# A change to a kernel

A Trainium2 kernel in raw Bass. Each change is traced through the code before it is run; then its result is given, and at the end why.

## The inputs

From the reference program:

~~~python
kernel_name = 'mk_seq_preln_d1_jaxref_r8_7f64cf'
_drawn_inputs = setup_inputs
def setup_inputs(seed: int=0):
    np.random.seed(seed)
    _w = jnp.asarray
    def _L0_attn_setup():
        import jax, jax.numpy as jnp
        import numpy as np
        B, S, D, H = (2, 256, 256, 16)
        HD = D // H
        def _alibi_slopes(num_heads):
            ratio = 2.0 ** (-8.0 / num_heads)
            return ratio ** jnp.arange(1, num_heads + 1, dtype=jnp.float32)
        key = jax.random.key(seed)
        ks = jax.random.split(key, 9)
        sd = 1.0 / np.sqrt(D)
        inp = {'x': jax.random.normal(ks[0], (B, S, D), dtype=jnp.float32)}
        for i, name in enumerate(['Wq', 'Wk', 'Wv', 'Wo']):
            inp[name] = jax.random.normal(ks[1 + i], (D, D), dtype=jnp.float32) * sd
        for i, name in enumerate(['bq', 'bk', 'bv', 'bo']):
            inp[name] = jax.random.normal(ks[5 + i], (D,), dtype=jnp.float32) * 0.02
        return inp
    _L0_attn_in = _L0_attn_setup()
    def _L0_ffn_setup():
        import jax, jax.numpy as jnp
        import numpy as np
        EPS = 1e-08
        def _quantize(w):
            gamma = jnp.mean(jnp.abs(w))
            return jnp.clip(jnp.round(w / (gamma + EPS)), -1.0, 1.0)
        def _bitlinear(x, w):
            return jnp.matmul(x, _quantize(w).T)
        key = jax.random.key(seed)
        k1, k2, k3, k4 = jax.random.split(key, 4)
        d, h = (256, 704)
        x = jax.random.normal(k1, (4, 256, d), dtype=jnp.float32)
        w1 = jax.random.normal(k2, (h, d), dtype=jnp.float32)
        w2 = jax.random.normal(k3, (h, d), dtype=jnp.float32)
        w3 = jax.random.normal(k4, (d, h), dtype=jnp.float32)
        return {'x': x, 'w1': w1, 'w2': w2, 'w3': w3}
    _L0_ffn_in = _L0_ffn_setup()
    _d = {'L0_attn_x': _L0_attn_in['x'], 'L0_attn_Wq': _L0_attn_in['Wq'], 'L0_attn_bq': _L0_attn_in['bq'], 'L0_attn_Wk': _L0_attn_in['Wk'], 'L0_attn_bk': _L0_attn_in['bk'], 'L0_attn_Wv': _L0_attn_in['Wv'], 'L0_attn_bv': _L0_attn_in['bv'], 'L0_attn_Wo': _L0_attn_in['Wo'], 'L0_attn_bo': _L0_attn_in['bo'], 'L0_ffn_w1': _L0_ffn_in['w1'], 'L0_ffn_w2': _L0_ffn_in['w2'], 'L0_ffn_w3': _L0_ffn_in['w3']}
    _x0 = _d['L0_attn_x']
    _d['L0_attn_x'] = jax.random.normal(jax.random.fold_in(jax.random.key(seed), 1), (1, 2048, 256), dtype=_x0.dtype)
    del _x0
    return _d
def setup_inputs(seed=0):
    import zlib
    import numpy as np
    out = dict(_drawn_inputs(seed))
    spreads = {}
    factors = {'L0_attn_bq': 6.572, 'L0_attn_bk': 8.0}
    for name, (base, spread) in spreads.items():
        noise = np.random.default_rng([zlib.crc32(name.encode()), seed]).standard_normal(out[name].shape)
        drawn = base * np.exp(spread * noise) if base else spread * noise
        out[name] = jnp.asarray(drawn.astype(out[name].dtype))
    for name, factor in factors.items():
        out[name] = (out[name] * factor).astype(out[name].dtype)
    return out
~~~

## The kernel

This version passes the check below. Parts that the changes do not touch are left out, as marked.

~~~python
import concourse.bass as bass
from concourse import mybir
from contextlib import ExitStack
def preln_layer(nc, x, Wq, bq, Wk, bk, Wv, bv, Wo, bo, w1, w2, w3, alibi, out):
    F32, F32R, BF16 = mybir.dt.float32, mybir.dt.float32r, mybir.dt.bfloat16
    ALU = mybir.AluOpType
    ACT = mybir.ActivationFunctionType
    AX = mybir.AxisListType
    _, T, D = x.shape
    FH = w1.shape[0]
    H = 16
    HD = D // H
    P = 128
    CH = 512
    NCH = T // CH
    TPC = CH // P
    G = 4
    NHG = H // G
    KT = D // P
    FT = (FH + P - 1) // P
    FROWS = [min(P, FH - i * P) for i in range(FT)]
    HALF = CH // 2
    EPS = 1e-5
    QEPS = 1e-8
    NEG = -3.0e38
    VW = HD + 1
    R_ALIBI = 4 * HD
    R_MAX = 96
    R_END = R_MAX + 2
    KSLOTS, QSLOTS, PSLOTS = 8, 3, 6
    SBANKS, MBANKS = 3, 3
    K_DMAS, Q_DMAS, PART_DMAS = 2, 3, 2 * (P // (G * HD))
    units = [(c, hg) for c in range(NCH) for hg in range(NHG)]
    NU = len(units)
    n_steps = [TPC * (c + 1) for c, _ in units]
    first_step = [sum(n_steps[:u]) for u in range(NU + 1)]
    NS = first_step[NU]
    phase0 = [first_step[c * NHG] for c in range(NCH)] + [NS]
    steps = [(u, j) for u in range(NU) for j in range(n_steps[u])]
    piece0 = [sum(units[v][0] + 1 for v in range(u)) for u in range(NU + 1)]
    pieces = [(u, i) for u in range(NU) for i in range(units[u][0] + 1)]
    def n_turns(u):
        return G * TPC * (units[u][0] + 1)
    def turn_of(u, k):
        return k // (G * TPC), k // TPC % G, k % TPC
    def swap_step(u):
        v = u - 1
        return first_step[u] - (2 if n_steps[v] > TPC else 1)
    def turns_start(u):
        s0 = swap_step(u - 1) if u >= 2 else 0
        c, hg = units[u]
        return max(s0, phase0[c - 1] + 12) if hg == 0 and c >= 1 else s0
    step_turns = [[] for _ in range(NS)]
    step_swap = [None] * NS
    for u in range(1, NU):
        a, b = turns_start(u), swap_step(u)
        for s in range(a, b):
            step_turns[s] += [(u, k) for k in range(n_turns(u) * (s - a) // (b - a),
                                                     n_turns(u) * (s - a + 1) // (b - a))]
        step_swap[b] = u
    def early(s):
        return (3 * len(step_turns[s]) + 3) // 4
    bank_use = [("turn", 0, k) for k in range(n_turns(0))] + [("swap", 0)]
    for s in range(NS):
        e = early(s)
        bank_use += [("turn", *use) for use in step_turns[s][:e]]
        bank_use += [("swap", step_swap[s])] if step_swap[s] else []
        bank_use += [("turn", *use) for use in step_turns[s][e:]]
    use_no = {x: i for i, x in enumerate(bank_use)}
    turns_to = [0]
    for use in bank_use:
        turns_to.append(turns_to[-1] + (use[0] == "turn"))
    def pre_groups(c):
        return ([("xT", c, k) for k in range(KT)] + [("k", c, m) for m in range(KT)]
                + [("q", c, m) for m in range(KT)] + [("v", c, i) for i in range(TPC // 2)])
    weight_groups = [("w", i, k) for i in range(3) for k in range(2)]
    def post_groups(c):
        up = [[("up", c, h, m) for m in range(FT)] for h in range(2)]
        return ([("wo", c, 0), ("wo", c, 1), None, None, ("x2T", c, 0)] + up[0]
                + [("x2T", c, 1), ("down", c, 0), up[1][0], ("back", c, 0)] + up[1][1:]
                + [None, ("down", c, 1), None, ("back", c, 1)])
    side = [None] * NS
    for c in range(NCH):
        lst = pre_groups(c + 1) if c + 1 < NCH else [None] * len(pre_groups(0))
        lst = lst + (weight_groups if c == 0 else post_groups(c - 1))
        for i, g in enumerate(lst):
            side[phase0[c] + i] = g
    head_groups = pre_groups(0) + [("gamma",)]
    tail_groups = [g for g in post_groups(NCH - 1) if g]
    order = head_groups + [g for g in side if g] + tail_groups
    number = {g: i for i, g in enumerate(order)}
    READS_LAST = {"gamma": "v", "xT": "a", "k": "a", "q": "a", "v": "v", "w": "v", "wo": "v",
                  "x2T": "v", "up": "v", "down": "a", "back": "v"}
    NHEAD, NTAIL0 = len(head_groups), len(order) - len(tail_groups)
    bank_of, prev_user, emptied = [], [], []
    last = {}
    for i, g in enumerate(order):
        b = i % (1 + SBANKS) if i < NHEAD else (i - NTAIL0) % (1 + SBANKS) if i >= NTAIL0 else 0
        bank_of.append(b)
        prev_user.append(last.get(b))
# ... lines 101 to 103 left out
    LN_AT = {0: 10, 1: 20, 2: -9, 3: -9}
# ... lines 105 to 110 left out
    parts = nc.dram_tensor("parts", (2, NCH, NHG, 2, HD, G, CH), F32, kind="Internal").ap()
    alibi_parts = nc.dram_tensor("alibi_parts", (2, H, T), F32, kind="Internal").ap()
    rden_dram = nc.dram_tensor("rden_dram", (NCH, H, CH), F32, kind="Internal").ap()
    ctx_dram = nc.dram_tensor("ctx_dram", (NCH, NHG, G, 32, CH), F32, kind="Internal").ap()
    es = ExitStack()
    with es:
        def sb(name, shape, dt=F32):
            return es.enter_context(nc.sbuf_tensor(name, shape, dt))
        def sem(name):
            return es.enter_context(nc.semaphore(name))
# ... lines 121 to 124 left out
        xin = sb("xin", [P, TPC, D])
# ... lines 126 to 135 left out
        xn2 = work[:, 1024:2048].rearrange("p (t n) -> p t n", t=TPC)
        x1 = work[:, 2048:3072].rearrange("p (t n) -> p t n", t=TPC)
# ... lines 138 to 151 left out
        x2T = sb("x2T", [P, 2, KT, HALF], F32R)
# ... lines 153 to 158 left out
        bv_b, bo_b = sb("bv_b", [P, D]), sb("bo_b", [P, D])
# ... lines 160 to 166 left out
        rstd = sb("rstd", [P, TPC])
        pm = sb("pm", [P, 2, G * TPC, NCH])
        nm = sb("nm", [P, G * TPC])
        dens = sb("dens", [P, H * CH // P])
        mT = sb("mT", [G * TPC, 2, P])
        pS = es.enter_context(nc.psum_tensor("pS", [P, SBANKS, CH], F32))
        pO = es.enter_context(nc.psum_tensor("pO", [P, CH], F32))
        pM = es.enter_context(nc.psum_tensor("pM", [P, MBANKS, CH], F32))
        pW = es.enter_context(nc.psum_tensor("pW", [P, CH], F32))
        def bank(g):
            b = bank_of[number[g]]
            return pW[:, :] if b == 0 else pS[:, b - 1, :]
        x_in = sem("x_in")
        w_in = sem("w_in")
        raw_in = sem("raw_in")
        al_in = sem("al_in")
        al_out = sem("al_out")
        x1_in = sem("x1_in")
        const_ok = sem("const_ok")
        pad_ok = sem("pad_ok")
        rows_ok = sem("rows_ok")
        k_rows = sem("k_rows")
        q_rows = sem("q_rows")
        vself = sem("vself")
        pself = sem("pself")
# ... lines 192 to 194 left out
        xn2_ok = sem("xn2_ok")
# ... lines 196 to 199 left out
        side_v = sem("side_v")
# ... lines 201 to 218 left out
        rden_out = sem("rden_out")
        ctx_ok = sem("ctx_ok")
        xb_ok = sem("xb_ok")
        hid_ok = sem("hid_ok")
        lo_ok = sem("lo_ok")
        out_done = sem("out_done")
        print("SBUF left", nc.sbuf_bytes_remaining)
        block = es.enter_context(nc.Block())
        def diag(u, j):
            return max(0, j - TPC * units[u][0]) * P
        def is_diag(u, j):
            return j >= TPC * units[u][0]
        def max_bank(x):
            return pM[:, use_no[x] % MBANKS, :]
        def need_max_bank(eng, x):
            i = use_no[x] - MBANKS
            if i >= 0 and bank_use[i][0] == "turn":
                eng.wait_ge(max_free, turns_to[i + 1])
            elif i >= 0:
                eng.wait_ge(mT_ok, bank_use[i][1] + 1)
        def need_side(eng, g):
            eng.wait_ge(side_ready, number[g] + 1)
        def need_empty(eng, g):
            e, n = emptied[number[g]]
            eng.wait_ge(side_a if e == "a" else side_v, n)
        @block.sync
        def _(sp):
            def load_x(c):
                if c >= 1:
                    need_side(sp, ("xT", c - 1, KT - 1))
                sp.dma_start(xin[:, :, :], x[0, c * CH:(c + 1) * CH, :].rearrange("(t p) d -> p t d", p=P))\
                    .then_inc(x_in, 16)
            def load_x1(c):
                if c >= 1:
                    need_empty(sp, ("back", c - 1, 1))
                else:
                    need_side(sp, weight_groups[-1])
                sp.dma_start(x1, x[0, c * CH:(c + 1) * CH, :].rearrange("(t p) d -> p t d", p=P))\
                    .then_inc(x1_in, 16)
            def store_parts(g):
                i = split_no[g]
                w = 0 if g[0] == "q" else 1
                sp.wait_ge(split_ok, i + 1)
                for part in range(2):
                    for a in range(P // (G * HD)):
                        sp.dma_start(parts[w, g[1], g[2] * (P // (G * HD)) + a, part, :, :, :]
                                     .rearrange("d h n -> h d n"),
                                     qk_hl[a * G * HD:(a + 1) * G * HD, i % 2, part, :])\
                            .then_inc(parts_out[i % 2], 16)
            def parts_there(c):
                for i in range(2):
                    n = sum(split_no[g] % 2 == i for g in splits if g[1] <= c)
                    sp.wait_ge(parts_out[i], PART_DMAS * 16 * n)
# ... lines 272 to 301 left out
            def load_m(v):
                sp.wait_ge(mT_ok, v + 1)
                for part in range(2):
                    sp.dma_start(qst[R_MAX + part:R_MAX + part + 1, v % QSLOTS, :, :].bitcast(F32)
                                 .rearrange("o h (t n) -> o (h t) n", n=P),
                                 mT[:, part, :]).then_inc(m_in, 16)
            def store_ctx(u):
                sp.wait_ge(ctx_saved, u + 1)
                c, hg = units[u]
                sp.dma_start(ctx_dram[c, hg, :, :, :].rearrange("h r n -> (h r) n"), ctx_raw[:, :])\
                    .then_inc(ctx_out, 16)
            def load_ctx(c):
                sp.wait_ge(ctx_out, 16 * NHG * (c + 1))
                need_side(sp, ("x2T", c - 1, 1) if c >= 1 else weight_groups[-1])
                by_head = ctx_dram[c, :, :, :, :].rearrange("g h r n -> (g h) r n")
                sp.dma_start(dens[:, :], by_head[:, HD, :].rearrange("h (i n) -> h i n", i=P // H))\
                    .then_inc(den_in, 16)
                for m in range(KT):
                    sp.dma_start(ctx_c[:, m, :], by_head[m * P // HD:(m + 1) * P // HD, 0:HD, :])\
                        .then_inc(ctx_in, 16)
            def spread_rden(c):
                sp.wait_ge(rden_ok, c + 1)
                sp.dma_start(rden_dram[c, :, :].rearrange("h (i n) -> (h i) n", i=P // H), dens[:, :])\
                    .then_inc(rden_out, 16)
                sp.wait_ge(rden_out, 16 * (c + 1))
                for m in range(KT):
                    rows = rden_dram[c, m * P // HD:(m + 1) * P // HD, :].rearrange("h (a n) -> h a n", a=1)
                    sp.dma_start(den_c[:, m, :], rows.to_broadcast([P // HD, HD, CH])).then_inc(ctx_in, 16)
            def store_out(c, h):
                need_empty(sp, ("back", c, h))
                t0 = c * CH + h * HALF
                sp.dma_start(out[0, t0:t0 + HALF, :].rearrange("(t p) d -> p t d", p=P), fin)\
                    .then_inc(out_done, 16)
            load_x(0)
# ... lines 336 to 345 left out
            FF = (FT - 1) * P
# ... lines 347 to 381 left out
            for s, (u, j) in enumerate(steps):
# ... lines 383 to 393 left out
                if step_swap[s]:
                    load_m(step_swap[s])
                if j == 0 and u >= 1:
                    store_ctx(u - 1)
                if ph == 1 and c >= 1:
                    load_ctx(c - 1)
                    load_x1(c - 1)
                if ph == 3 and c + 2 < NCH:
                    load_x(c + 2)
                if ph == 4 and c >= 1:
                    spread_rden(c - 1)
            store_ctx(NU - 1)
            load_ctx(NCH - 1)
            load_x1(NCH - 1)
            spread_rden(NCH - 1)
            for h in range(2):
                store_out(NCH - 1, h)
            sp.wait_ge(out_done, 16 * 2 * NCH)
        @block.gpsimd
        def _(pool):
            chain = [0]
            def link(ins):
                chain[0] += 1
                ins.then_inc(pself, 1)
                pool.wait_ge(pself, chain[0])
            link(nc.gpsimd.memset(mhalf[:, :], -0.5))
            for i in range(2):
                ins = nc.gpsimd.memset(w_rows[i][FROWS[FT - 1]:P, FT - 1, :], 0.0)
            ins.then_inc(pad_ok, 1)
            pool.wait_ge(pad_ok, 1)
            link(nc.gpsimd.memset(ident[:, :], 0.0))
            link(nc.gpsimd.affine_select(out=ident[:, :], in_=ident[:, :], compare_op=ALU.not_equal, fill=1.0,
# ... lines 426 to 431 left out
            link(nc.gpsimd.affine_select(out=maskb[:, :], in_=maskb[:, :], compare_op=ALU.is_ge, fill=NEG,
                                         base=0, pattern=[[1, P]], channel_multiplier=-1))
            nc.gpsimd.memset(ones, 1.0).then_inc(const_ok, 1)
            pool.wait_ge(const_ok, 1)
            def power(n):
                pool.wait_ge(var_ok, n)
                nc.gpsimd.tensor_tensor(rstd[:, :], ve[:, :], mhalf[:, :], ALU.pow).then_inc(rstd_ok, 1)
                pool.wait_ge(rstd_ok, n)
            def add_bo(c):
                pool.wait_ge(x1_in, 16 * (c + 1))
                for t in range(TPC):
                    ins = nc.gpsimd.tensor_tensor(x1[:, t, :], x1[:, t, :], bo_b[:, :], ALU.add)
                    ins.then_inc(xb_ok, 1)
                    pool.wait_ge(xb_ok, TPC * c + t + 1)
            def lo_part(g):
                i, m, rows = up_no[g], g[3], FROWS[g[3]]
                pool.wait_ge(hid_ok, i + 1)
                nc.gpsimd.tensor_tensor(hT[0:rows, 1, m, :], hid[0:rows, i % 2, :],
                                        hT[0:rows, 0, m, :].bitcast(F32), ALU.subtract).then_inc(lo_ok, 1)
                pool.wait_ge(lo_ok, i + 1)
            def key_rows(n):
                nc.gpsimd.memset(kst[R_ALIBI:R_END, n, :, :].bitcast(F32), 1.0).then_inc(k_rows, 1)
                pool.wait_ge(k_rows, n + 1)
            def query_rows(n):
                link(nc.gpsimd.memset(qst[R_ALIBI:R_MAX, n, :, :].bitcast(F32), 0.0))
                nc.gpsimd.memset(qst[R_ALIBI:R_ALIBI + 2, n, :, :].bitcast(F32), 1.0).then_inc(q_rows, 1)
                pool.wait_ge(q_rows, n + 1)
            def split_lo(g):
                i = split_no[g]
                need_empty(pool, g)
                hi, lo = qk_hl[:, i % 2, 0, :], qk_hl[:, i % 2, 1, :]
                nc.gpsimd.tensor_tensor(lo.bitcast(F32R), qk_f[:, :], hi, ALU.subtract).then_inc(split_ok, 1)
                pool.wait_ge(split_ok, i + 1)
            key_rows(0)
            power(1)
# ... lines 467 to 474 left out
            for n in range(2, KSLOTS):
                key_rows(n)
            powers = 2
            pool.wait_ge(w_in, 128)
            for s, (u, j) in enumerate(steps):
                c = units[u][0]
                ph = s - phase0[c]
                g = side[s - 1] if s else None
                if g and g[0] in "kq":
                    split_lo(g)
                if g and g[0] == "up":
                    lo_part(g)
                if ph == 2 and c >= 1:
                    add_bo(c - 1)
                if (ph == 11 and c >= 1) or (ph == LN_AT[c] + 1):
                    powers += 1
                    power(powers)
            add_bo(NCH - 1)
            power(powers + 1)
            for g in tail_groups:
                if g[0] == "up":
                    lo_part(g)
        @block.scalar
        def _(act):
            def side_op(g):
                kind = g[0]
                if kind == "xT":
                    need_side(act, g)
                    if g[1] >= 1:
                        need_side(act, ("v", g[1] - 1, 1))
                    nc.scalar.activation(xnT[:, g[2], :], bank(g), ACT.Copy).then_inc(side_a, 1)
                elif kind in "kq":
                    need_side(act, g)
                    i = split_no[g]
                    if i >= 1:
                        act.wait_ge(split_ok, i)
                    if i >= 2:
                        act.wait_ge(parts_out[i % 2], PART_DMAS * 16 * (i // 2))
                    b, sc = (bias_k, 1.0) if kind == "k" else (bias_q, HD ** -0.5)
                    nc.scalar.activation(qk_f[:, :], bank(g), ACT.Identity, bias=b[:, g[2]:g[2] + 1], scale=sc)
                    nc.scalar.activation(qk_hl[:, i % 2, 0, :].bitcast(F32R), bank(g), ACT.Identity,
                                         bias=b[:, g[2]:g[2] + 1], scale=sc).then_inc(side_a, 1)
                elif kind == "x2T":
                    need_side(act, g)
                    if g[2] == 1 or g[1] >= 1:
                        need_side(act, ("up", g[1] - 1 + g[2], 1 - g[2], FT - 1))
                    nc.scalar.activation(x2T[:, 0, :, :], bank(g).rearrange("p (k n) -> p k n", k=KT), ACT.Copy)\
                        .then_inc(half_a, 1)
                elif kind == "up":
                    i, rows = up_no[g], FROWS[g[3]]
                    need_side(act, g)
                    if i >= 2:
                        act.wait_ge(hid_ok, i - 1)
                    nc.scalar.activation(th[0:rows, i % 2, :], bank(g)[0:rows, 0:HALF], ACT.Tanh, scale=0.5)\
                        .then_inc(half_a, 1)
                elif kind == "down":
                    need_side(act, g)
                    if g[2] == 1 or g[1] >= 1:
                        need_side(act, ("back", g[1] - 1 + g[2], 1 - g[2]))
                    nc.scalar.activation(yT, bank(g).rearrange("p (m n) -> p m n", m=KT), ACT.Copy, scale=0.5)\
                        .then_inc(side_a, 1)
            def exps(s, h):
                u, j = steps[s]
                n = G * s + h
                q0 = diag(u, j)
                act.wait_ge(scores_ready, n + 1)
                if n >= PSLOTS:
                    act.wait_ge(pv_done, n - PSLOTS + 1)
                if n == 0:
                    act.wait_ge(tern_ok, 3)
                nc.scalar.activation(probs[:, n % PSLOTS, q0:CH], pS[:, n % SBANKS, q0:CH], ACT.Exp)\
                    .then_inc(probs_ready, 1)
            def save_ctx(u):
                act.wait_ge(pv_done, G * first_step[u + 1])
                if u >= 1:
                    act.wait_ge(ctx_out, 16 * u)
                nc.scalar.activation(ctx_raw[:, :], pO[:, :], ACT.Copy).then_inc(ctx_saved, 1)
# ... lines 552 to 559 left out
                wr = w_rows[i].rearrange("p t n -> p (t n)")
                nc.scalar.activation(tern[i], wr, ACT.Abs, accum_out=wsum[:, i:i + 1])\
                    .then_inc(wsum_ok, 1)
            for s, (u, j) in enumerate(steps):
                for h in range(G):
                    exps(s, h)
                    if h == 0 and s and side[s - 1]:
                        side_op(side[s - 1])
                if j == 0 and u >= 1:
                    save_ctx(u - 1)
            save_ctx(NU - 1)
            for g in tail_groups:
                side_op(g)
        @block.tensor
        def _(pe):
            def side_group(g):
                kind = g[0]
                if prev_user[number[g]] is not None:
# ... lines 578 to 618 left out
                elif kind == "x2T":
                    pe.wait_ge(xn2_ok, g[1] + 1)
                    for k in range(KT):
                        for i in range(2):
# ... lines 623 to 648 left out
            def max_turn(u, k):
                i, h, t = turn_of(u, k)
                c = units[u][0]
                if k == 0:
                    pe.wait_ge(q_in[u % QSLOTS], Q_DMAS * 16 * (u // QSLOTS + 1))
                n = piece0[u] + i
                if h == 0 and t == 0:
                    pe.wait_ge(k_in[n % KSLOTS], K_DMAS * 16 * (n // KSLOTS + 1))
                x = ("turn", u, k)
                need_max_bank(pe, x)
                N = CH if i < c else (t + 1) * P
                pe.matmul(max_bank(x)[:, 0:N], qst[0:R_MAX, u % QSLOTS, h, t * P:(t + 1) * P],
                          kst[0:R_MAX, n % KSLOTS, h, 0:N], start=True, stop=True).then_inc(max_ready, 1)
            def swap_max(u):
                x = ("swap", u)
                need_max_bank(pe, x)
                pe.wait_ge(nm_ok, u + 1)
                pe.transpose(max_bank(x)[0:G * TPC, 0:P], nm[:, :], ident[:, :]).then_inc(max_ready, 1)
            def scores(s, h):
                u, j = steps[s]
                n = G * s + h
                if n >= SBANKS:
                    pe.wait_ge(probs_ready, n - SBANKS + 1)
                if j == 0 and h == 0:
                    pe.wait_ge(m_in, 32 * (u + 1))
                q0 = diag(u, j)
                sl = (piece0[u] + j // TPC) % KSLOTS
                b = j % TPC * P
                ins = pe.matmul(pS[:, n % SBANKS, q0:CH], kst[0:R_END, sl, h, b:b + P],
                                qst[0:R_END, u % QSLOTS, h, q0:CH], start=True, stop=not is_diag(u, j))
                if is_diag(u, j):
                    ins = pe.matmul(pS[:, n % SBANKS, q0:q0 + P], identb[:, :], maskb[:, :], start=False, stop=True)
                ins.then_inc(scores_ready, 1)
            def weighted(s):
                u, j = steps[s]
                q0 = diag(u, j)
                if j == 0 and u >= 1:
                    pe.wait_ge(ctx_saved, u)
                for h in range(G):
                    pe.wait_ge(probs_ready, G * s + h + 1)
                    pe.matmul(pO[32 * h:32 * h + VW, q0:CH], vals[:, j, units[u][1] * G + h, :],
                              probs[:, (G * s + h) % PSLOTS, q0:CH], start=j == 0, stop=j == n_steps[u] - 1)\
                        .then_inc(pv_done, 1)
            pe.wait_ge(const_ok, 1)
            pe.wait_ge(w_in, 128)
            for g in pre_groups(0):
                side_group(g)
            for k in range(n_turns(0)):
                max_turn(0, k)
            side_group(("gamma",))
            swap_max(0)
            pe.wait_ge(rows_ok, 1)
            for g in head_groups:
                need_empty(pe, g)
            for s, (u, j) in enumerate(steps):
                e = early(s)
                for h in range(G):
                    scores(s, h)
                    for use in step_turns[s][e * h // G:e * (h + 1) // G]:
                        max_turn(*use)
                if step_swap[s]:
                    swap_max(step_swap[s])
                if s:
                    weighted(s - 1)
                for use in step_turns[s][e:]:
                    max_turn(*use)
                if side[s]:
                    side_group(side[s])
            weighted(NS - 1)
            pe.wait_ge(probs_ready, G * NS)
            for g in tail_groups:
                side_group(g)
        @block.vector
        def _(dve):
            chain = [0]
            def link(ins):
                chain[0] += 1
                ins.then_inc(vself, 1)
                dve.wait_ge(vself, chain[0])
            def variances(src, t0, t1):
                for t in range(t0, t1):
                    ins = nc.vector.bn_stats(st[:, t, :], src[:, t, :])
                link(ins)
                for t in range(t0, t1):
                    ins = nc.vector.bn_aggr(mv[:, t, :], st[:, t, :])
                link(ins)
            def var_eps():
                nc.vector.tensor_scalar(ve[:, :], mv[:, :, 1], EPS, None, ALU.add).then_inc(var_ok, 1)
            def normalise(dst, src, n):
                dve.wait_ge(rstd_ok, n)
                for t in range(TPC):
                    ins = nc.vector.tensor_scalar(dst[:, t, :], src[:, t, :], mv[:, t, 0:1], rstd[:, t:t + 1],
                                                  ALU.subtract, ALU.mult)
                return ins
            def side_op(g):
                kind = g[0]
                if kind == "v":
                    need_side(dve, g)
                    t0 = g[1] * TPC + 2 * g[2]
                    for t in range(2):
                        ins = nc.vector.tensor_tensor(vals[:, t0 + t, :, 0:HD],
                                                      bank(g)[:, t * D:(t + 1) * D].rearrange("p (h d) -> p h d", h=H),
                                                      bv_b[:, :].rearrange("p (h d) -> p h d", h=H), ALU.add)
                    ins.then_inc(side_v, 1)
                elif kind == "w":
                    need_side(dve, g)
                    if g[1] < 2:
                        dst, n = (w1T, w2T)[g[1]][:, g[2], :], FH
                        nc.vector.tensor_scalar(dst, bank(g).bitcast(BF16)[:, 0:n], -1.0, None, ALU.add)\
                            .then_inc(side_v, 1)
                    else:
                        a = 3 * g[2]
                        full = 3 if g[2] == 0 else 2
                        src = bank(g).bitcast(BF16)[:, 0:3 * D].rearrange("p (t n) -> p t n", t=3)
                        ins = nc.vector.tensor_scalar(w3T[:, a:a + full, :], src[:, 0:full, :], -1.0, None, ALU.add)
                        if full == 2:
                            r = FROWS[FT - 1]
                            ins = nc.vector.tensor_scalar(w3T[0:r, FT - 1, :], src[0:r, 2, :], -1.0, None, ALU.add)
                        ins.then_inc(side_v, 1)
                elif kind == "wo":
                    need_side(dve, g)
                    if g[2] == 0:
                        dve.wait_ge(xb_ok, TPC * (g[1] + 1))
                    t0 = 2 * g[2]
                    nc.vector.tensor_tensor(x1[:, t0:t0 + 2, :], bank(g).rearrange("p (t n) -> p t n", t=2),
                                            x1[:, t0:t0 + 2, :], ALU.add).then_inc(side_v, 1)
                    need_empty(dve, g)
                    variances(x1, t0, t0 + 2)
                    if g[2] == 1:
                        var_eps()
                elif kind == "x2T":
                    dve.wait_ge(half_a, half_no[g] + 1)
                    nc.vector.tensor_tensor(x2T[:, 1, :, :], bank(g).rearrange("p (k n) -> p k n", k=KT),
                                            x2T[:, 0, :, :].bitcast(F32), ALU.subtract).then_inc(side_v, 1)
                elif kind == "up":
                    i, m, rows = up_no[g], g[3], FROWS[g[3]]
                    dve.wait_ge(half_a, half_no[g] + 1)
                    if i >= 2:
                        dve.wait_ge(lo_ok, i - 1)
                    nc.vector.scalar_tensor_tensor(out=hid[0:rows, i % 2, :], in0=th[0:rows, i % 2, :], scalar=1.0,
                                                   in1=bank(g)[0:rows, HALF:CH], op0=ALU.add, op1=ALU.mult)\
                        .then_inc(side_v, 1)
                    need_empty(dve, g)
                    if m == 0 and i >= FT:
                        prev = ups[i - 1]
                        need_side(dve, ("down", prev[1], prev[2]))
                    nc.vector.tensor_copy(hT[0:rows, 0, m, :], hid[0:rows, i % 2, :]).then_inc(hid_ok, 1)
                elif kind == "back":
                    need_side(dve, g)
                    n = 2 * g[1] + g[2]
                    if n:
                        dve.wait_ge(out_done, 16 * n)
                    nc.vector.tensor_tensor(fin, bank(g).rearrange("p (t n) -> p t n", t=2),
                                            x1[:, 2 * g[2]:2 * g[2] + 2, :], ALU.add).then_inc(side_v, 1)
            def max_turn(u, k):
                i, h, t = turn_of(u, k)
                x = ("turn", u, k)
                bank = max_bank(x)
                if k == 0 and u >= 2:
                    dve.wait_ge(nm_ok, u - 1)
                dve.wait_ge(max_ready, use_no[x] + 1)
                dst = pm[:, u % 2, h * TPC + t, i:i + 1]
                if i < units[u][0]:
                    nc.vector.tensor_reduce(dst, bank, AX.X, ALU.max).then_inc(max_free, 1)
                else:
                    sc = bank[:, 0:(t + 1) * P]
                    nc.vector.tensor_tensor_reduce(out=sc, in0=sc, in1=mask[:, CH - (t + 1) * P:CH], scale=1.0,
                                                   scalar=NEG, op0=ALU.add, op1=ALU.max, accum_out=dst)\
                        .then_inc(max_free, 1)
            def negate(u):
                dve.wait_ge(max_free, turns_to[use_no[("turn", u, n_turns(u) - 1)] + 1])
                if u >= 1:
                    dve.wait_ge(max_ready, use_no[("swap", u - 1)] + 1)
                nc.vector.tensor_reduce(nm[:, :], pm[:, u % 2, :, 0:units[u][0] + 1], AX.X, ALU.max, negate=True)\
                    .then_inc(nm_ok, 1)
            def split_max(u):
                x = ("swap", u)
                dve.wait_ge(max_ready, use_no[x] + 1)
                if u >= 1:
                    dve.wait_ge(m_in, 32 * u)
                m = max_bank(x)[0:G * TPC, 0:P]
                link(nc.vector.tensor_copy(mT[:, 0, :].bitcast(F32R), m))
                nc.vector.tensor_tensor(mT[:, 1, :].bitcast(F32R), m, mT[:, 0, :], ALU.subtract).then_inc(mT_ok, 1)
            def invert(c):
                dve.wait_ge(den_in, 16 * (c + 1))
                nc.vector.reciprocal(dens[:, :], dens[:, :]).then_inc(rden_ok, 1)
            def norm_ctx(c):
                dve.wait_ge(ctx_in, 16 * 2 * KT * (c + 1))
                nc.vector.tensor_tensor(ctx_c, ctx_c, den_c, ALU.mult).then_inc(ctx_ok, 1)
            dve.wait_ge(al_in, 16)
            link(nc.vector.tensor_copy(al[:, 1, :].bitcast(F32R), al[:, 0, :]))
# ... lines 840 to 842 left out
            var_eps()
            normalise(xin, xin, 1).then_inc(xn_ok, 1)
            nc.vector.memset(pO[:, :], 0.0)
            nc.vector.memset(vals[:, :, :, HD:VW], 1.0).then_inc(rows_ok, 1)
            dve.wait_ge(w_in, 128)
            need_side(dve, ("xT", 0, KT - 1))
            dve.wait_ge(x_in, 32)
            variances(xin, 0, TPC)
            var_eps()
            for g in head_groups:
                if g[0] == "v":
                    side_op(g)
            normalise(xin, xin, 2).then_inc(xn_ok, 1)
            for k in range(n_turns(0)):
                max_turn(0, k)
            negate(0)
            split_max(0)
            g = ("gamma",)
            need_side(dve, g)
            link(nc.vector.tensor_scalar(thr[:, 1, 0:3], bank(g)[:, 0:3], 1.0 / (FH * D), QEPS, ALU.mult, ALU.add))
            link(nc.vector.tensor_scalar(thr[:, 0, 0:3], thr[:, 1, 0:3], 0.5, None, ALU.mult))
            nc.vector.tensor_scalar(thr[:, 1, 0:3], thr[:, 0, 0:3], -1.0, None, ALU.mult).then_inc(side_v, 1)
            need_empty(dve, g)
            for i in range(3):
                link(nc.vector.tensor_scalar(tern_v[i], w_rows[i], thr[:, 0, i:i + 1], None, ALU.is_gt))
                nc.vector.scalar_tensor_tensor(out=tern_v[i], in0=w_rows[i], scalar=thr[:, 1, i:i + 1],
                                               in1=tern_v[i], op0=ALU.is_ge, op1=ALU.add).then_inc(tern_ok, 1)
            rstds = 2
            for s, (u, j) in enumerate(steps):
                c = units[u][0]
                ph = s - phase0[c]
                e = early(s)
                for use in step_turns[s][:e // 2]:
                    max_turn(*use)
                if s and side[s - 1]:
                    side_op(side[s - 1])
                for use in step_turns[s][e // 2:e]:
                    max_turn(*use)
                if step_swap[s]:
                    split_max(step_swap[s])
                if ph == 4 and c >= 1:
                    invert(c - 1)
                if ph == 7 and c >= 1:
                    norm_ctx(c - 1)
                if ph == 12 and c >= 1:
                    rstds += 1
                    normalise(xn2, x1, rstds).then_inc(xn2_ok, 1)
                if ph == LN_AT[c]:
                    dve.wait_ge(x_in, 16 * (c + 3))
                    variances(xin, 0, TPC)
                    var_eps()
                if ph == LN_AT[c] + 2:
                    rstds += 1
                    normalise(xin, xin, rstds).then_inc(xn_ok, 1)
                for use in step_turns[s][e:]:
                    max_turn(*use)
                if s + 1 < NS and step_swap[s + 1]:
                    negate(step_swap[s + 1])
            if side[NS - 1]:
                side_op(side[NS - 1])
            invert(NCH - 1)
            norm_ctx(NCH - 1)
            for g in tail_groups:
                side_op(g)
                if g[:1] == ("wo",) and g[2] == 1:
                    rstds += 1
                    normalise(xn2, x1, rstds).then_inc(xn2_ok, 1)
_INS = ["L0_attn_x", "L0_attn_Wq", "L0_attn_bq", "L0_attn_Wk", "L0_attn_bk", "L0_attn_Wv", "L0_attn_bv",
        "L0_attn_Wo", "L0_attn_bo", "L0_ffn_w1", "L0_ffn_w2", "L0_ffn_w3"]
def _alibi_table(heads, tokens):
    import numpy as np
    ratio = np.float32(2.0 ** (-8.0 / heads))
    slopes = ratio ** np.arange(1, heads + 1, dtype=np.float32)
    distances = np.arange(1 - tokens, 1, dtype=np.float32)
    return (slopes[:, None] * distances[None, :]).astype(np.float32).reshape(128, -1)
def kernel(**inputs):
    import numpy as _np
# ... lines 920 to 924 left out
    for name in _INS:
        a = _np.ascontiguousarray(inputs[name])
        arrays[f"in_{name}"] = a
        args.append(nc.dram_tensor(f"in_{name}", a.shape, _mybir.dt.from_np(a.dtype), kind="ExternalInput").ap())
    table = _alibi_table(16, inputs["L0_attn_x"].shape[1])
    arrays["alibi"] = table
    args.append(nc.dram_tensor("alibi", table.shape, _mybir.dt.float32, kind="ExternalInput").ap())
    shape = inputs["L0_attn_x"].shape
    args.append(nc.dram_tensor("out_0", shape, _mybir.dt.float32, kind="ExternalOutput").ap())
# ... lines 934 to 937 left out
~~~

## The check

Each version is built for the chip and then run in the instruction-level simulator with its race detector on. The run must end, and the outputs must be finite and agree with the reference within bounds. A version can fail by a data race, a semaphore race, a deadlock, NaN or inf, wrong values, a read of memory that it has not written, or a refusal by the build. The simulator fills memory that was never written with NaN and refuses most reads of bytes that still belong to an earlier tile.

## Change 1, to the kernel above

~~~diff
--- before.py
+++ after.py
@@ -58,14 +58,13 @@
             step_turns[s] += [(u, k) for k in range(n_turns(u) * (s - a) // (b - a),
                                                      n_turns(u) * (s - a + 1) // (b - a))]
         step_swap[b] = u
-    def early(s):
-        return (3 * len(step_turns[s]) + 3) // 4
+    def turns_after(s, h):
+        t, g = step_turns[s], G - 1
+        return t[(len(t) * h + g - 1) // g:(len(t) * (h + 1) + g - 1) // g] if h < g else []
     bank_use = [("turn", 0, k) for k in range(n_turns(0))] + [("swap", 0)]
     for s in range(NS):
-        e = early(s)
-        bank_use += [("turn", *use) for use in step_turns[s][:e]]
+        bank_use += [("turn", *use) for use in step_turns[s]]
         bank_use += [("swap", step_swap[s])] if step_swap[s] else []
-        bank_use += [("turn", *use) for use in step_turns[s][e:]]
     use_no = {x: i for i, x in enumerate(bank_use)}
     turns_to = [0]
     for use in bank_use:
@@ -79,14 +78,20 @@
         return ([("wo", c, 0), ("wo", c, 1), None, None, ("x2T", c, 0)] + up[0]
                 + [("x2T", c, 1), ("down", c, 0), up[1][0], ("back", c, 0)] + up[1][1:]
                 + [None, ("down", c, 1), None, ("back", c, 1)])
+    POST_AT = [None, 8, 8, 56]
     side = [None] * NS
+    spill = []
     for c in range(NCH):
-        lst = pre_groups(c + 1) if c + 1 < NCH else [None] * len(pre_groups(0))
-        lst = lst + (weight_groups if c == 0 else post_groups(c - 1))
+        lst = pre_groups(c + 1) if c + 1 < NCH else []
+        lst = lst + (weight_groups if c == 0 else [None] * (POST_AT[c] - len(lst)) + post_groups(c - 1))
         for i, g in enumerate(lst):
-            side[phase0[c] + i] = g
-    head_groups = pre_groups(0) + [("gamma",)]
-    tail_groups = [g for g in post_groups(NCH - 1) if g]
+            if phase0[c] + i < NS:
+                side[phase0[c] + i] = g
+            elif g:
+                spill.append(g)
+    head_groups = pre_groups(0)
+    head_groups[-2:-2] = [("gamma",)]
+    tail_groups = spill + [g for g in post_groups(NCH - 1) if g]
     order = head_groups + [g for g in side if g] + tail_groups
     number = {g: i for i, g in enumerate(order)}
     READS_LAST = {"gamma": "v", "xT": "a", "k": "a", "q": "a", "v": "v", "w": "v", "wo": "v",
@@ -173,6 +178,8 @@
         pO = es.enter_context(nc.psum_tensor("pO", [P, CH], F32))
         pM = es.enter_context(nc.psum_tensor("pM", [P, MBANKS, CH], F32))
         pW = es.enter_context(nc.psum_tensor("pW", [P, CH], F32))
+        def x1_of(c):
+            return x1 if c < NCH - 1 else xin[:, :, :]
         def bank(g):
             b = bank_of[number[g]]
             return pW[:, :] if b == 0 else pS[:, b - 1, :]
@@ -222,7 +229,6 @@
         hid_ok = sem("hid_ok")
         lo_ok = sem("lo_ok")
         out_done = sem("out_done")
-        print("SBUF left", nc.sbuf_bytes_remaining)
         block = es.enter_context(nc.Block())
         def diag(u, j):
             return max(0, j - TPC * units[u][0]) * P
@@ -249,11 +255,13 @@
                 sp.dma_start(xin[:, :, :], x[0, c * CH:(c + 1) * CH, :].rearrange("(t p) d -> p t d", p=P))\
                     .then_inc(x_in, 16)
             def load_x1(c):
-                if c >= 1:
+                if c == 0:
+                    need_side(sp, weight_groups[-1])
+                elif c < NCH - 1:
                     need_empty(sp, ("back", c - 1, 1))
                 else:
-                    need_side(sp, weight_groups[-1])
-                sp.dma_start(x1, x[0, c * CH:(c + 1) * CH, :].rearrange("(t p) d -> p t d", p=P))\
+                    need_side(sp, ("xT", c, KT - 1))
+                sp.dma_start(x1_of(c), x[0, c * CH:(c + 1) * CH, :].rearrange("(t p) d -> p t d", p=P))\
                     .then_inc(x1_in, 16)
             def store_parts(g):
                 i = split_no[g]
@@ -312,7 +320,7 @@
                     .then_inc(ctx_out, 16)
             def load_ctx(c):
                 sp.wait_ge(ctx_out, 16 * NHG * (c + 1))
-                need_side(sp, ("x2T", c - 1, 1) if c >= 1 else weight_groups[-1])
+                need_side(sp, ("wo", c - 1, 1) if c >= 1 else weight_groups[-1])
                 by_head = ctx_dram[c, :, :, :, :].rearrange("g h r n -> (g h) r n")
                 sp.dma_start(dens[:, :], by_head[:, HD, :].rearrange("h (i n) -> h i n", i=P // H))\
                     .then_inc(den_in, 16)
@@ -324,6 +332,8 @@
                 sp.dma_start(rden_dram[c, :, :].rearrange("h (i n) -> (h i) n", i=P // H), dens[:, :])\
                     .then_inc(rden_out, 16)
                 sp.wait_ge(rden_out, 16 * (c + 1))
+                if c >= 1:
+                    need_side(sp, ("x2T", c - 1, 1))
                 for m in range(KT):
                     rows = rden_dram[c, m * P // HD:(m + 1) * P // HD, :].rearrange("h (a n) -> h a n", a=1)
                     sp.dma_start(den_c[:, m, :], rows.to_broadcast([P // HD, HD, CH])).then_inc(ctx_in, 16)
@@ -398,16 +408,18 @@
                 if ph == 1 and c >= 1:
                     load_ctx(c - 1)
                     load_x1(c - 1)
+                    if c == NCH - 1:
+                        load_x1(c)
                 if ph == 3 and c + 2 < NCH:
                     load_x(c + 2)
                 if ph == 4 and c >= 1:
                     spread_rden(c - 1)
             store_ctx(NU - 1)
             load_ctx(NCH - 1)
-            load_x1(NCH - 1)
             spread_rden(NCH - 1)
-            for h in range(2):
-                store_out(NCH - 1, h)
+            for g in tail_groups:
+                if g[0] == "back":
+                    store_out(g[1], g[2])
             sp.wait_ge(out_done, 16 * 2 * NCH)
         @block.gpsimd
         def _(pool):
@@ -440,7 +452,7 @@
             def add_bo(c):
                 pool.wait_ge(x1_in, 16 * (c + 1))
                 for t in range(TPC):
-                    ins = nc.gpsimd.tensor_tensor(x1[:, t, :], x1[:, t, :], bo_b[:, :], ALU.add)
+                    ins = nc.gpsimd.tensor_tensor(x1_of(c)[:, t, :], x1_of(c)[:, t, :], bo_b[:, :], ALU.add)
                     ins.then_inc(xb_ok, 1)
                     pool.wait_ge(xb_ok, TPC * c + t + 1)
             def lo_part(g):
@@ -479,21 +491,23 @@
             for s, (u, j) in enumerate(steps):
                 c = units[u][0]
                 ph = s - phase0[c]
-                g = side[s - 1] if s else None
+                g = side[s]
                 if g and g[0] in "kq":
                     split_lo(g)
                 if g and g[0] == "up":
                     lo_part(g)
                 if ph == 2 and c >= 1:
                     add_bo(c - 1)
-                if (ph == 11 and c >= 1) or (ph == LN_AT[c] + 1):
+                if ph == 2 and c == NCH - 1:
+                    add_bo(c)
+                if (c >= 1 and ph == POST_AT[c] + 2) or ph == LN_AT[c] + 1:
                     powers += 1
                     power(powers)
-            add_bo(NCH - 1)
-            power(powers + 1)
             for g in tail_groups:
                 if g[0] == "up":
                     lo_part(g)
+                if g == ("wo", NCH - 1, 1):
+                    power(powers + 1)
         @block.scalar
         def _(act):
             def side_op(g):
@@ -563,8 +577,8 @@
             for s, (u, j) in enumerate(steps):
                 for h in range(G):
                     exps(s, h)
-                    if h == 0 and s and side[s - 1]:
-                        side_op(side[s - 1])
+                    if h == 2 and side[s]:
+                        side_op(side[s])
                 if j == 0 and u >= 1:
                     save_ctx(u - 1)
             save_ctx(NU - 1)
@@ -691,29 +705,25 @@
                         .then_inc(pv_done, 1)
             pe.wait_ge(const_ok, 1)
             pe.wait_ge(w_in, 128)
-            for g in pre_groups(0):
+            for g in head_groups:
                 side_group(g)
             for k in range(n_turns(0)):
                 max_turn(0, k)
-            side_group(("gamma",))
             swap_max(0)
             pe.wait_ge(rows_ok, 1)
             for g in head_groups:
                 need_empty(pe, g)
             for s, (u, j) in enumerate(steps):
-                e = early(s)
                 for h in range(G):
                     scores(s, h)
-                    for use in step_turns[s][e * h // G:e * (h + 1) // G]:
+                    for use in turns_after(s, h):
                         max_turn(*use)
+                    if h == 1 and side[s]:
+                        side_group(side[s])
+                if s:
+                    weighted(s - 1)
                 if step_swap[s]:
                     swap_max(step_swap[s])
-                if s:
-                    weighted(s - 1)
-                for use in step_turns[s][e:]:
-                    max_turn(*use)
-                if side[s]:
-                    side_group(side[s])
             weighted(NS - 1)
             pe.wait_ge(probs_ready, G * NS)
             for g in tail_groups:
@@ -770,10 +780,11 @@
                     if g[2] == 0:
                         dve.wait_ge(xb_ok, TPC * (g[1] + 1))
                     t0 = 2 * g[2]
-                    nc.vector.tensor_tensor(x1[:, t0:t0 + 2, :], bank(g).rearrange("p (t n) -> p t n", t=2),
-                                            x1[:, t0:t0 + 2, :], ALU.add).then_inc(side_v, 1)
+                    rows = x1_of(g[1])
+                    nc.vector.tensor_tensor(rows[:, t0:t0 + 2, :], bank(g).rearrange("p (t n) -> p t n", t=2),
+                                            rows[:, t0:t0 + 2, :], ALU.add).then_inc(side_v, 1)
                     need_empty(dve, g)
-                    variances(x1, t0, t0 + 2)
+                    variances(rows, t0, t0 + 2)
                     if g[2] == 1:
                         var_eps()
                 elif kind == "x2T":
@@ -799,7 +810,7 @@
                     if n:
                         dve.wait_ge(out_done, 16 * n)
                     nc.vector.tensor_tensor(fin, bank(g).rearrange("p (t n) -> p t n", t=2),
-                                            x1[:, 2 * g[2]:2 * g[2] + 2, :], ALU.add).then_inc(side_v, 1)
+                                            x1_of(g[1])[:, 2 * g[2]:2 * g[2] + 2, :], ALU.add).then_inc(side_v, 1)
             def max_turn(u, k):
                 i, h, t = turn_of(u, k)
                 x = ("turn", u, k)
@@ -849,14 +860,7 @@
             dve.wait_ge(x_in, 32)
             variances(xin, 0, TPC)
             var_eps()
-            for g in head_groups:
-                if g[0] == "v":
-                    side_op(g)
             normalise(xin, xin, 2).then_inc(xn_ok, 1)
-            for k in range(n_turns(0)):
-                max_turn(0, k)
-            negate(0)
-            split_max(0)
             g = ("gamma",)
             need_side(dve, g)
             link(nc.vector.tensor_scalar(thr[:, 1, 0:3], bank(g)[:, 0:3], 1.0 / (FH * D), QEPS, ALU.mult, ALU.add))
@@ -867,24 +871,28 @@
                 link(nc.vector.tensor_scalar(tern_v[i], w_rows[i], thr[:, 0, i:i + 1], None, ALU.is_gt))
                 nc.vector.scalar_tensor_tensor(out=tern_v[i], in0=w_rows[i], scalar=thr[:, 1, i:i + 1],
                                                in1=tern_v[i], op0=ALU.is_ge, op1=ALU.add).then_inc(tern_ok, 1)
+            for g in head_groups:
+                if g[0] == "v":
+                    side_op(g)
+            for k in range(n_turns(0)):
+                max_turn(0, k)
+            negate(0)
+            split_max(0)
             rstds = 2
             for s, (u, j) in enumerate(steps):
                 c = units[u][0]
                 ph = s - phase0[c]
-                e = early(s)
-                for use in step_turns[s][:e // 2]:
-                    max_turn(*use)
-                if s and side[s - 1]:
-                    side_op(side[s - 1])
-                for use in step_turns[s][e // 2:e]:
+                for use in step_turns[s]:
                     max_turn(*use)
                 if step_swap[s]:
                     split_max(step_swap[s])
+                if side[s]:
+                    side_op(side[s])
                 if ph == 4 and c >= 1:
                     invert(c - 1)
                 if ph == 7 and c >= 1:
                     norm_ctx(c - 1)
-                if ph == 12 and c >= 1:
+                if c >= 1 and ph == POST_AT[c] + 3:
                     rstds += 1
                     normalise(xn2, x1, rstds).then_inc(xn2_ok, 1)
                 if ph == LN_AT[c]:
@@ -894,19 +902,17 @@
                 if ph == LN_AT[c] + 2:
                     rstds += 1
                     normalise(xin, xin, rstds).then_inc(xn_ok, 1)
-                for use in step_turns[s][e:]:
-                    max_turn(*use)
                 if s + 1 < NS and step_swap[s + 1]:
                     negate(step_swap[s + 1])
-            if side[NS - 1]:
-                side_op(side[NS - 1])
-            invert(NCH - 1)
-            norm_ctx(NCH - 1)
-            for g in tail_groups:
+            for i, g in enumerate(tail_groups):
+                if i == 4:
+                    invert(NCH - 1)
+                if g == ("wo", NCH - 1, 0):
+                    norm_ctx(NCH - 1)
                 side_op(g)
-                if g[:1] == ("wo",) and g[2] == 1:
+                if g == ("wo", NCH - 1, 1):
                     rstds += 1
-                    normalise(xn2, x1, rstds).then_inc(xn2_ok, 1)
+                    normalise(xn2, x1_of(NCH - 1), rstds).then_inc(xn2_ok, 1)
 _INS = ["L0_attn_x", "L0_attn_Wq", "L0_attn_bq", "L0_attn_Wk", "L0_attn_bk", "L0_attn_Wv", "L0_attn_bv",
         "L0_attn_Wo", "L0_attn_bo", "L0_ffn_w1", "L0_ffn_w2", "L0_ffn_w3"]
 def _alibi_table(heads, tokens):
~~~

### Trace

1. The diff, in order.
   - `early` becomes `turns_after`. `bank_use` now lists a step's turns, then its swap (`pM`, `max_ready`, `max_free`).
   - `POST_AT = [None, 8, 8, 56]` and `spill` move the side groups. `gamma` goes before the two `v` head groups (bank numbers of `pW`/`pS`).
   - `x1_of(c)`: chunk 3 uses `xin` in place of `x1`.
   - `load_x1` gets a new wait for chunk 3. `load_ctx` waits on `wo`, and the `den_c` load waits on `x2T`.
   - SP issues `load_x1(3)` at phase 1 of chunk 3. The tail stores follow `tail_groups`.
   - Pool uses `side[s]`, runs `add_bo(3)` at phase 2, and moves the powers.
   - ACT, PE and DVE run `side[s]` in step s itself. DVE handles gamma before `v` and the turns. In the tail, `invert`, `norm_ctx` and `normalise` move.

2. Numbers. T = 2048, so NCH = 4; units take 4, 8, 12, 16 steps; `phase0 = [0, 16, 48, 96, 160]`, NS = 160. `pre_groups` has 8 entries and `post_groups` 24. Chunk 1 fills 16..47, chunk 2 fills 48..79. In chunk 3 `post_groups(2)` starts at 96+56 = 152, so entries 0..7 (`wo`, `wo`, two None, `x2T0`, three `up`) land at 152..159. The 14 remaining real groups spill. `tail_groups` is spill plus `post_groups(3)`.

3. Can the PE/DVE turn order differ from `bank_use`? `turns_after` with g = 3 covers [0, len) over h = 0..2 and gives [] at h = 3. For len 16 the cuts are 0, 6, 11, 16. The swap follows `weighted(s - 1)`, after all turns. DVE runs all turns and then `split_max`. The order is the same on both engines.

4. Does a side group inside its own step deadlock? PE issues it after `scores(s, 1)`. ACT takes it after `exps(s, 2)`, whose score needs only `probs_ready` of earlier exps. DVE takes it after `split_max`, whose swap PE issues after `weighted(s-1)`; that needs only step s-1 exps and, at a unit start, `ctx_saved`, which ACT makes in step s-1's unit-start or this step after `exps`. For j == 0 of step s-1, `save_ctx` ran at the end of ACT's step s-1 and waits `pv_done` of the previous unit, issued by `weighted(s-2)` in PE step s-1. No cycle appears.

5. Head order. `order` is xT, xT, k, k, q, q, gamma, v, v, with numbers 0..8. DVE's `side_v` increments now go gamma 1, v 2 and 3, matching the order. Gamma needs the ACT sums, and the ACT head groups before it need nothing from `v`. The first in-loop group reuses bank 0 after number 8, `v(0,1)`. PE also runs `need_empty` on every head group before scores touch `pS`. `side_group`'s own waits are partly left out.

6. Post groups. `norm_ctx` at phase 7 precedes `wo` at 8; var at 9, `power` at 10, `normalise` at 11, `x2T` at 12. Chunk 3: 56, 57, 58, 59, 60. Powers: 2 in the head, LN_AT gives 2, chunks 1..3 give 3, tail makes 8; DVE's `rstds` also ends at 8.

7. Buffers of the relaxed `load_ctx`. `ctx_c` is refilled after `wo(c-1,1)` is complete on PE; its reader is `wo`. `dens` is refilled after `rden_out` for the previous chunk. The `den_c` load keeps `need_side(sp, ("x2T", c - 1, 1))`. The aliasing lines are left out, and the printed waits cover the uses seen.

8. Tail. `x2T(2,1)` is spill index 3; `invert(3)` comes at i == 4, so `spread_rden(3)` gets `rden_ok` 4 and its `x2T` wait. `back(2,1)` waits `out_done` 80, which needs `store_out(2,0)`, issued after `spread_rden(3)`. `norm_ctx(3)` precedes `wo(3,0)`, after the spill. No circle.

9. `xin` as chunk 3's residual. `load_x(3)` is the last load of x for the norm (c = 1). Its normalised rows are read by `xT(3, ·)` at steps 48 and 49. `load_x1(3)` waits `need_side(sp, ("xT", c, KT - 1))`, so the refill follows the read. Nothing else writes `xin` until `add_bo(3)`, which waits `x1_in` 64. The buffer itself is ordered.

10. The semaphore of that refill. At phase 1 of chunk 3 (step 97) SP runs
   `load_x1(c - 1)` and then `if c == NCH - 1: load_x1(c)`.
   Chunk 2's load waits on `back(1,1)` being emptied (side step 79) and issues with `.then_inc(x1_in, 16)`. Chunk 3's load waits only on `xT(3,1)`, ready since step 49, so it issues at once, with the same `.then_inc(x1_in, 16)`. Nothing waits on `x1_in` between them on SP.
   Before: `x1_in` = 32. Both loads in flight take it to 64. Pool's `add_bo(2)` waits `x1_in` >= 16*3 = 48. Can chunk 3's increments meet it? The Trainium skill (DMA: Bandwidth & Descriptors) states that a DMA's 16 is up to sixteen separate +1 writes from engines that finish independently, that DMAs on one queue are not completion-ordered, and that two in-flight DMAs sharing a semaphore let a threshold for the first pass early. So 48 can be reached with 8 from each, while `x1` is still partly unloaded.

11. Does another line order them? In the version before, `load_x1(3)` came after the loop behind `need_empty(sp, ("back", 2, 1))`, which implies `add_bo(2)` had consumed 48. That wait is gone for chunk 3. `need_side(xT, 3, 1)` says nothing of chunk 2's load. Pool has no second semaphore for `x1`. Question: do printed places already wait for a partial count with two DMAs in flight? `ctx_in` is awaited at 16*2*KT*(c+1), the whole count issued; `m_in` at 32 per swap, with `split_max` holding back the next; `parts_out` is split in two by parity because two stores overlap. `x_in` 32 follows `xT(0,1)`, hence the first load. The suspicion stands.

12. Consequence. `add_bo(2)` could read and write `x1` rows while the DMA still writes them, so a data race accompanies it. The root is a wait that different increments can meet, present on every schedule since both DMAs issue back to back.

13. Forecast: the orders of turns, side groups and tail close. The shared `x1_in` at step 97 is the one fault found, certain in the code; the race detector should report it as a semaphore race, with a data race on `x1` the next likeliest label.

Verdict before the run: it fails with a semaphore race (chance of passing: 10 in 100).

### Result

The version failed with a semaphore race.

~~~text
SemaphoreRace: Pool (I-817) waits for semaphore $105 x1_in >= 48, which can be met by SP (I-510) (incremented it to 48) and also by SP (I-512) (incremented it to 64): on hardware the wait may pass after either.
~~~

## Trying a fix

Step 10 found it: Pool's wait for 48 is `add_bo(2)`, I-510 is likely `load_x1(2)`, and I-512, which raises `x1_in` to 64, likely `load_x1(3)`. The repair must order the second load after the first one's completion; a wait on SP suffices and leaves the counts intact.

~~~diff
--- before.py
+++ after.py
@@ -262,4 +262,5 @@
                 else:
                     need_side(sp, ("xT", c, KT - 1))
+                    sp.wait_ge(x1_in, 16 * c)
                 sp.dma_start(x1_of(c), x[0, c * CH:(c + 1) * CH, :].rearrange("(t p) d -> p t d", p=P))\
                     .then_inc(x1_in, 16)
~~~

With c = 3, SP waits for 48 before it issues the load that leads to 64, so those increments follow all that `add_bo(2)` counts. Chunk 2's load is already issued and needs nothing later from SP, so no circle arises. No semaphore or space is added. The remaining risk is a second fault hidden behind the first, chiefly in the relaxed `load_ctx` wait, whose buffer aliases are partly left out. Chance of passing: 77 in 100.

The patched version passed the check.

The pass confirms that `x1_in` was the only fault the check stopped at; the patched version was not run on a chip. The patch cures the fault, but adds more order than needed: the two loads no longer overlap, and SP's later work waits too. "The repair must order the second load" is too strong: a semaphore of its own for chunk 3's load, awaited in `add_bo(3)`, would also separate the counts.

## Why change 1 failed

A wait for at least a count is safe from an increment it did not count if that increment is ordered after the wait, or after the increments it counted. The old `need_empty` wait gave the first order; the patch gives the second.

A run on a chip could go wrong: by the Trainium skill (DMA: Bandwidth & Descriptors) each load's +1 writes land independently, so Pool could add `bo_b` to rows of `x1` not yet loaded.

The trace in hindsight. The forecast was right. Step 10 decided it, and step 11 correctly names the removed `("back", 2, 1)` wait.

Step 4 has one false clause: `ctx_saved` comes "or this step after `exps`". When step s-1 has j == 0, `save_ctx` runs on ACT in step s-1 only; units have at least 4 steps. The step also leaves out that `exps(s, 2)` waits `pv_done` for head 0 of `weighted(s - 1)`, which PE issues after `scores(s, 3)`; of ACT's work in step s that score needs only `exps(s, 0)`, so no cycle arises. The conclusion is unaffected.

Step 12's data race on `x1` is a possible consequence, which the message does not report; in the patched version the wait can no longer pass early.

Step 5 on `side_group` and step 7 on aliasing partly rested on left-out lines. The patched version's pass settles the doubts about deadlock and values for the check.

To carry over. When a change lets increments of one semaphore land side by side, check whether any wait counts only some of them, and which removed wait used to hold the others back.
